# A change to a kernel

A Trainium2 kernel in raw Bass. Each change is traced through the code before it is run; then its result is given, and at the end why.

## The inputs

From the reference program:

~~~python
kernel_name = 'mk_sandwich_d1_jaxref_r4_36db59'
~~~

The reference program's inputs, by name, type and shape:

~~~text
L0_attn_x: float32 [8, 512, 512]
L0_attn_W_dkv: float32 [512, 128]
L0_attn_b_dkv: float32 [128]
L0_attn_W_dq: float32 [512, 128]
L0_attn_b_dq: float32 [128]
L0_attn_W_uk: float32 [128, 0]
L0_attn_b_uk: float32 [0]
L0_attn_W_uv: float32 [128, 512]
L0_attn_b_uv: float32 [512]
L0_attn_W_uq: float32 [128, 0]
L0_attn_b_uq: float32 [0]
L0_attn_W_qr: float32 [128, 512]
L0_attn_b_qr: float32 [512]
L0_attn_W_kr: float32 [512, 512]
L0_attn_b_kr: float32 [512]
L0_attn_W_o: float32 [512, 512]
L0_attn_b_o: float32 [512]
L0_ffn_SU_ug: float32 [512]
L0_ffn_SU_dp: float32 [2048]
L0_ffn_Wscale_ug: float32 [4096]
L0_ffn_Wscale_dp: float32 [512]
L0_ffn_W_up: float32 [2048, 512]
L0_ffn_W_gate: float32 [2048, 512]
L0_ffn_W_down: float32 [512, 2048]
~~~

## The kernel

This version passes the check below. Parts that the changes do not touch are left out, as marked.

~~~python
from contextlib import ExitStack
import numpy as np
import concourse.bass as bass
from concourse import mybir
F32 = mybir.dt.float32
F16 = mybir.dt.float16
U32 = mybir.dt.uint32
ALU = mybir.AluOpType
ACT = mybir.ActivationFunctionType
AX = mybir.AxisListType
RMAX = bass.bass_isa.ReduceOp.max
P = 128
NB, S, D = 8, 512, 512
T = S // P
KT = D // P
NH, DH = 16, 32
HG = P // DH
NG = NH // HG
INTER = 2048
NJ = INTER // P
HALF = 256
STACK = 3 * DH
EPS = 1e-5
PASSES = ((0, 0), (0, 1), (1, 0))
W_TOP = 16.0
D_TOP = 256.0
Q_SHIFT, K_SHIFT = 2.0 ** -17, 2.0 ** -4
V_SHIFT = 2.0 ** -12
MAX_SHIFT = 2.0 ** 15
# ... lines 30 to 36 stand in the diff
        out += [("gate", f), ("up", f)]
        if f >= 2:
            out.append(("down", f - 2))
        if f == NJ + 2:
            out += [("fin", 0, 0), ("fin", 0, 1)]
    return out + [("down", 2 * NJ - 2), ("down", 2 * NJ - 1), ("fin", 1, 0), ("fin", 1, 1)]
FILL = (
    "01010102021101000002",
    "0101001001001001001100010010010010001001001001100",
    "0101001001001001001100010010010010001001001001100",
    "0101001001001001001100010010010010001001001001100",
    "01010010010010010011000101001001001001001001102",
    "01020200002020210",
)
def att_steps():
    start = [("x", 0), ("x", 1), ("xn", 0), ("xn", 1), ("ln1", 0), ("x", 2), ("ln1", 1), ("x", 3), ("xn", 2), ("xn", 3),
             ("ln1", 2), ("ln1", 3), ("c", 1), ("c", 0), ("v", 0), ("v", 1), ("v", 2), ("v", 3), ("proj", 0, 0), ("proj", 0, 1)]
    groups = []
    for g in range(NG):
        out = [("stack", g, w, j) for w in range(2) for j in range(2)]
# ... lines 57 to 73 left out
def weave(plan, ffn, ahead):
# ... lines 75 to 80 left out
    for step in plan:
# ... lines 82 to 84 left out
        elif isinstance(step, int):
# ... lines 86 to 94 left out
BOTH = weave(PLAN, FFN, AHEAD)
HEAD = [(d, s) for d, s in BOTH if d == 0]
REST = [(0, s) for s in FFN[AHEAD:]]
ITEMS = [s for s in ATT if s[0] in ("ln1", "c", "v", "proj", "stack", "smax", "maxrow", "st", "o", "ln2")]
ITEM = {s: n for n, s in enumerate(ITEMS)}
IPB = len(ITEMS) // 2
assert len(ITEMS) % 2 == 0
SCRATCH = [s for s in ATT if s[0] in ("xn", "proj", "norm", "on")]
SCR = {s: n for n, s in enumerate(SCRATCH)}
NS = len(SCRATCH)
NST = NG * 2 * T * 2
NAV = NG * 2 * T
def setup_block(nc, a, ps, ps16, sem, sb, w):
    with ExitStack() as stage:
        def tmp(name, shape, dt=F32):
            return sb(name, shape, dt, stage)
        scale = w["scale"]
        nat = [tmp("nat0", [P, NJ, D]), tmp("nat1", [P, NJ, D])]
        fly = tmp("fly", [P, 2048])
# ... lines 114 to 123 stand in the diff
        ws_up = tmp("ws_up", [P, NJ])
        ws_gate = tmp("ws_gate", [P, NJ])
        ws_dp = tmp("ws_dp", [P, KT])
        prod = tmp("prod", [P, NJ])
        m_own = tmp("m_own", [P, C_N])
        m_all = tmp("m_all", [P, C_N])
        m_bias = tmp("m_bias", [P, 8])
        bound = tmp("bound", [P, C_N])
        inv = tmp("inv", [P, C_N])
        one = tmp("one", [P, 8])
# ... lines 134 to 146 stand in the diff
        s_whi, s_wlo = sem("s_whi"), sem("s_wlo")
# ... lines 148 to 164 stand in the diff
            sp.dma_start(attr[:, A_KR:A_KR + KT, :], a["W_kr"].rearrange("(k p) n -> p k n", p=P)).then_inc(s_attw, 16)
            sp.dma_start(attr[:, A_O:A_O + KT, :], a["W_o"].rearrange("(k p) n -> p k n", p=P)).then_inc(s_attw, 16)
            sp.dma_start(attr[:, A_DQ, :].rearrange("p (k n) -> p k n", k=KT),
                         a["W_dq"].rearrange("(k p) n -> p k n", p=P)).then_inc(s_attw, 16)
            sp.dma_start(attr[:, A_DKV, :].rearrange("p (k n) -> p k n", k=KT),
                         a["W_dkv"].rearrange("(k p) n -> p k n", p=P)).then_inc(s_attw, 16)
            sp.dma_start(attr[:, A_QR, :], a["W_qr"]).then_inc(s_attw, 16)
            sp.dma_start(attr[:, A_UV, :], a["W_uv"]).then_inc(s_attw, 16)
            for m, (name, s) in enumerate((("W_up", s_up), ("W_gate", s_gate))):
                src = a[name].rearrange("(i p) n -> p i n", p=P)
# ... lines 175 to 181 stand in the diff
        def _(pool):
            nc.gpsimd.memset(ident32[:], 0.0).then_inc(s_pool, 1)
            nc.gpsimd.memset(w["ident"][:], 0.0).then_inc(s_pool, 1)
            pool.wait_ge(s_pool, 2)
# ... lines 186 to 212 stand in the diff
                sc.dma_start(dst, a[name].partition_broadcast(P)).then_inc(s_bias, 16)
            small = [(b_uv_col[:], a["b_uv"].rearrange("(k p) -> p k", p=P)),
                     (c_raw[:, 0:1], a["b_dq"].rearrange("(p o) -> p o", o=1)),
                     (c_raw[:, 1:2], a["b_dkv"].rearrange("(p o) -> p o", o=1)),
                     (su_ug[:], a["SU_ug"].rearrange("(k p) -> p k", p=P)),
                     (su_dp[:], a["SU_dp"].rearrange("(k p) -> p k", p=P)),
                     (ws_up[:], a["Wscale_ug"][0:INTER].rearrange("(k p) -> p k", p=P)),
                     (ws_gate[:], a["Wscale_ug"][INTER:2 * INTER].rearrange("(k p) -> p k", p=P)),
                     (ws_dp[:], a["Wscale_dp"].rearrange("(k p) -> p k", p=P)),
                     (w["rope"][:], a["rope"].rearrange("i (t p) d -> p i t d", p=P)),
# ... lines 223 to 231 stand in the diff
                nonlocal hp
                for i in range(n_tiles):
                    sc.wait_ge(s_hp, hp + 1)
# ... lines 235 to 242 stand in the diff
                        if tc >= 4:
# ... lines 244 to 270 stand in the diff
                done += len(stages(m))
                pe.wait_ge(s_add, done)
                pe.wait_ge(s_sub, done)
                for q in range(4):
                    if tr >= 4:
                        pe.wait_ge(s_tc, tr - 3)
                    for i in range(4):
                        blk = (i * 4 + q) if m < 2 else (q * 4 + i)
                        mm = nc.tensor.transpose(ps[:, tr % 4, i * P:(i + 1) * P], natural(m, c)[:, blk * P:(blk + 1) * P],
                                                 ident32[:])
                    mm.then_inc(s_tp, 1)
                    tr += 1
# ... lines 283 to 288 stand in the diff
                                         start=True, stop=True).then_inc(s_hp, 1)
                        hp += 1
# ... lines 291 to 297 stand in the diff
        def _(dve):
            chain = [0]
            def link(ins):
                chain[0] += 1
                ins.then_inc(s_own, 1)
                dve.wait_ge(s_own, chain[0])
            ts, tt_, stt = nc.vector.tensor_scalar, nc.vector.tensor_tensor, nc.vector.scalar_tensor_tensor
            def biggest(out_, in_, ax=AX.X):
                link(nc.vector.tensor_reduce(out_, in_, ax, ALU.max, apply_absolute_value=True))
            link(nc.vector.memset(w["ones"][:], 1.0))
            for pick, rows, value in ((w["pick_q"], (0, 64), ROW_SHIFT), (w["pick_k"], (32, 96), 1.0)):
                link(nc.vector.memset(pick[:], 0.0))
                for r in rows:
                    link(nc.vector.memset(pick[r:r + 1, :], value))
            link(nc.vector.memset(m_own[:], 0.0))
            link(nc.vector.memset(one[:], 1.0))
            dve.wait_ge(s_small, 16 * 10)
            dve.wait_ge(s_bias, 16 * 3)
            for k in range(KT):
                link(ts(b_uv_rep[:, k, :], had[:], 0.0, b_uv_col[:, k:k + 1], ALU.mult, ALU.add))
            nc.vector.memset(one[:], 1.0).then_inc(s_bo, 1)
            link(tt_(prod[:], ws_up[:], ws_gate[:], ALU.mult))
            link(tt_(prod[:], prod[:], su_dp[:], ALU.mult))
            dve.wait_ge(s_attw, 16 * 6)
            for col, lo, n in ((C_KR, A_KR, KT), (C_O, A_O, KT), (C_DQ, A_DQ, 1), (C_DKV, A_DKV, 1), (C_QR, A_QR, 1),
                               (C_UV, A_UV, 1)):
# ... lines 324 to 340 stand in the diff
                link(ts(bound[:, cs], bound[:, cs], 1e-30, None, ALU.max))
                link(ts(bound[:, cs].bitcast(U32), bound[:, cs].bitcast(U32), 0x7F800000, None, ALU.bitwise_and))
                link(nc.vector.reciprocal(inv[:, cs], bound[:, cs]))
# ... lines 344 to 351 stand in the diff
                     op0=ALU.mult, op1=ALU.max))
            scale_of(C_KR, W_TOP)
            link(ts(m_bias[:, 2:3], m_bias[:, 1:2], sc1(C_DQ), 2.0 ** -22, ALU.mult, ALU.mult))
            link(tt_(bound[:, C_QR:C_QR + 1], m_bias[:, 2:3], m_all[:, C_QR:C_QR + 1], ALU.max))
            scale_of(C_QR, W_TOP)
# ... lines 357 to 381 stand in the diff
            bias_rows(w["bias_qk"], b512[:, 0, :], (32, 96), sc1(C_KR), 1.0)
            bias_rows(w["bias_qk"], b512[:, 1, :], (0, 64), m_bias[:, 6:7], 1.0)
            link(ts(m_bias[:, 7:8], m_bias[:, 4:5], sc1(C_O), None, ALU.mult))
            bias_rows(w["bias_o"], bo, (0, 64), m_bias[:, 7:8], 1.0 / ROW_SHIFT)
            link(ts(w["eps_y"][:], m_bias[:, 7:8], m_bias[:, 7:8], EPS, ALU.mult, ALU.mult))
            link(ts(w["exp_scale"][:], bound[:, C_DQ:C_DQ + 1], bound[:, C_QR:C_QR + 1], 1.0 / W_TOP ** 2,
                    ALU.mult, ALU.mult))
# ... lines 389 to 404 stand in the diff
                for i in range(n_tiles):
                    hi, lo = dst(i)
                    dve.wait_ge(s_whi, hp + 1)
                    stt(out=lo, in0=ps[:, 4 + hp % 4, :], scalar=fac(i), in1=hi, op0=ALU.mult,
                        op1=ALU.subtract).then_inc(s_wlo, 1)
                    hp += 1
            def up_low(m, c):
# ... lines 412 to 443 stand in the diff
    with ctx:
        def sb(name, shape, dt, where=ctx):
            return where.enter_context(nc.sbuf_tensor(name, shape, dt))
        def sem(name):
            return ctx.enter_context(nc.semaphore(name))
        ps = ctx.enter_context(nc.psum_tensor("ps", [P, 8, 512], F32))
        ps16 = ps[:].bitcast(F16)
        att_w = sb("att_w", [P, A_N, 2, 512], F16)
        up_w = sb("up_w", [P, KT, 2, INTER], F16)
        gate_w = sb("gate_w", [P, KT, 2, INTER], F16)
        down_w = sb("down_w", [P, NJ, 2, D], F16)
        att_raw = att_w[:].rearrange("p a b n -> p (a b n)").bitcast(F32).rearrange("p (a n) -> p a n", a=A_N)
        down_raw = down_w[:].rearrange("p a b n -> p (a b n)").bitcast(F32).rearrange("p (a n) -> p a n", a=NJ)
        bias_qk = sb("bias_qk", [P, 512], F16)
        bias_o = sb("bias_o", [P, 512], F16)
        pick_q = sb("pick_q", [P, P], F16)
        pick_k = sb("pick_k", [P, P], F16)
        ident = sb("ident", [P, P], F16)
        ones = sb("ones", [P, DH], F16)
        rope = sb("rope", [P, 4, T, DH], F32)
        scale = sb("scale", [P, C_N], F32)
# ... lines 465 to 467 left out
        eps_f = sb("eps_f", [P, 1], F32)
        half_gate = sb("half_gate", [P, NJ], F32)
        mhalf = sb("mhalf", [P, 1], F32)
        setup_block(nc, a, ps, ps16, sem, sb, dict(
            att_w=att_w, up_w=up_w, gate_w=gate_w, down_w=down_w, att_raw=att_raw, down_raw=down_raw,
            bias_qk=bias_qk, bias_o=bias_o, pick_q=pick_q, pick_k=pick_k, ident=ident, ones=ones, rope=rope,
            scale=scale, c_bias=c_bias, exp_scale=exp_scale, eps_y=eps_y, eps_f=eps_f,
            half_gate=half_gate, mhalf=mhalf))
        xt = sb("xt", [P, 2, D], F32)
        scr = sb("scr", [P, 2, D], F32)
        nhl = sb("nhl", [P, 2, D], F16)
        xT = sb("xT", [P, 2, KT, S], F16)
        cT = sb("cT", [P, 2, 2, S], F16)
        tok = sb("tok", [P, 2, T, HG, STACK], F16)
        mtok = sb("mtok", [P, T, HG, DH], F16)
        kT = sb("kT", [P, HG, S], F16)
        qT = sb("qT", [P, HG, S], F16)
        v = sb("v", [P, T, 2, D], F16)
        p32 = sb("p32", [P, 2, 512], F32)
        pr = sb("pr", [P, 2, 2, HG, HALF], F16)
        oT = sb("oT", [P, NG, 2, S], F16)
        x2T = sb("x2T", [P, 2, KT, S], F16)
        act = sb("act", [P, 2, HALF], F32)
        hid = sb("hid", [P, 2, 2, HALF], F16)
        yt = sb("yt", [P, 2, D], F32)
# ... lines 493 to 505 left out
        work = [ps[:, 0, :], ps[:, 1, :]]
        work16 = [ps16[:, 0, :], ps16[:, 1, :]]
        o_acc, den_acc = ps[:, 2, :], ps[:, 3, :]
        ffn_ps = [ps[:, 4, :], ps[:, 5, :]]
        down_ps = [ps[:, 6, :], ps[:, 7, :]]
        credit = {}
        def counted(name, per_batch):
            s = sem(name)
# ... lines 514 to 550 left out
        init_own = sem("init_own")
        primed = sem("primed")
        tok_init = sem("tok_init")
# ... lines 554 to 560 left out
        def run(eng, parts):
            def steps(b, plan):
                for delta, step in plan:
                    if step[0] in parts:
                        parts[step[0]](b + delta, *step[1:])
# ... lines 566 to 570 left out
        def _(sp):
            for s, n in credit.values():
                sp.sem_inc(s, n)
            sp.sem_inc(primed, 1)
# ... lines 575 to 577 left out
            def load_x(b, r):
                k = r % 2
                if r < 2:
                    sp.wait_ge(*of(ln2_norm, T, b - 1, T - 2 + r))
                    sp.wait_ge(*of(y_out[k], 16 * T // 2, b - 1, 16 * T // 2 - 1))
                elif r < T + 2:
                    sp.wait_ge(*of(ln1_norm, T, b, r - 2))
                else:
                    sp.wait_ge(*of(ln2_norm, T, b, r - 2 - T))
                    sp.wait_ge(*of(y_out[k], 16 * T // 2, b, 15))
                sp.dma_start(xt[:, k, :], x_v[b, r % T]).then_inc(x_in[k], 16)
# ... lines 589 to 594 left out
            def oy(b, t):
                sp.wait_ge(*of(y_ready, T, b, t))
                sp.dma_start(y_v[b, t], xt[:, t % 2, :]).then_inc(y_out[t % 2], 16)
# ... lines 598 to 600 left out
            def gate(b, f):
                if f % NJ == 8:
                    for tt in range(2):
                        n = 2 * (f // NJ) + tt
                        sp.wait_ge(*of(y_out[tt], 16 * T // 2, b, 16 * (n // 2) + 15))
                        sp.wait_ge(*of(out_done[tt], 16 * T // 2, b, 16 * (n // 2) - 1))
                        sp.dma_start(yt[:, tt, :], y_v[b, n]).then_inc(y_in[tt], 16)
            def fin(b, hf, tt):
                sp.wait_ge(*of(fin_done, T, b, 2 * hf + tt))
                sp.dma_start(out_v[b, 2 * hf + tt], yt[:, tt, :]).then_inc(out_done[tt], 16)
            run(sp, dict(x=x, proj=proj, oy=oy, on=on, gate=gate, fin=fin))
            for k in range(2):
                sp.wait_ge(*of(out_done[k], 16 * T // 2, NB - 1, 16 * T // 2 - 1))
                sp.wait_ge(*of(y_out[k], 16 * T // 2, NB - 1, 16 * T // 2 - 1))
        @block.tensor
        def _(pe):
            pe.wait_ge(primed, 1)
            pe.wait_ge(tok_init, 3)
            def item(b, step, *after):
                k = bank(step)
                pe.wait_ge(freed[k], (b + 1) * IPB + ITEM[step] // 2)
                other = [ITEM[s] // 2 + 1 for s in after if bank(s) != k]
                if other:
                    pe.wait_ge(freed[1 - k], (b + 1) * IPB + max(other))
                return k
            def transposes(b, step, split):
                k = item(b, step)
                pe.wait_ge(*of(scr_free, NS, b, SCR[split]))
                for part in range(2):
                    for kt in range(KT):
                        col = (part * KT + kt) * P
                        mm = nc.tensor.transpose(work16[k][:, col:col + P], nhl[:, part, kt * P:(kt + 1) * P], ident[:])
                mm.then_inc(filled[k], 1)
# ... lines 634 to 637 left out
            def c(b, w):
                step = ("c", w)
                k = item(b, step, ("ln1", T - 2), ("ln1", T - 1))
                for kt in range(KT):
                    for n, (pw, px) in enumerate(PASSES):
                        mm = nc.tensor.matmul(work[k], att_w[:, A_DQ + w, pw, kt * P:(kt + 1) * P], xT[:, px, kt, :],
                                              start=kt == n == 0, stop=kt == KT - 1 and n == 2)
                mm.then_inc(filled[k], 1)
            def v_(b, t):
                step = ("v", t)
                k = item(b, step, ("c", 1))
                for n, (pc, pw) in enumerate(PASSES):
                    mm = nc.tensor.matmul(work[k], cT[:, 1, pc, t * P:(t + 1) * P], att_w[:, A_UV, pw, :],
                                          start=n == 0, stop=n == 2)
                mm.then_inc(filled[k], 1)
            def proj(b, g, w):
# ... lines 654 to 660 left out
                for t in range(T):
                    for kt in range(KT if w == 0 else 1):
                        for pa, pw in PASSES:
                            lhs = xT[:, pa, kt, t * P:(t + 1) * P] if w == 0 else cT[:, 0, pa, t * P:(t + 1) * P]
                            tile = A_KR + kt if w == 0 else A_QR
                            mm = nc.tensor.matmul(work[k][:, t * P:(t + 1) * P], lhs, att_w[:, tile, pw, cols],
                                                  start=False, stop=True, skip_group_check=True)
                mm.then_inc(filled[k], 1)
            def stack(b, g, w, j):
# ... lines 670 to 672 left out
                for hh in range(2):
                    for t in range(T):
                        col = (hh * T + t) * P
                        mm = nc.tensor.transpose(work16[k][0:STACK, col:col + P], tok[:, w, t, 2 * j + hh, :], ident[:])
                mm.then_inc(filled[k], 1)
# ... lines 678 to 682 left out
            def maxrow(b, g, j):
# ... lines 684 to 686 left out
                for hh in range(2):
                    for t in range(T):
                        col = (hh * T + t) * P
                        mm = nc.tensor.transpose(work16[k][STACK:P, col:col + P], mtok[:, t, 2 * j + hh, :], ident[:])
                mm.then_inc(filled[k], 1)
            def st(b, g, u, j):
# ... lines 693 to 695 left out
                for hh in range(2):
                    mm = nc.tensor.matmul(work[k][:, hh * HALF:(hh + 1) * HALF], kT[:, 2 * j + hh, kt * P:(kt + 1) * P],
                                          qT[:, 2 * j + hh, qh * HALF:(qh + 1) * HALF], start=True, stop=True)
                mm.then_inc(filled[k], 1)
            def av(b, g, u):
# ... lines 701 to 709 left out
                for i, (pv, pp) in enumerate(PASSES):
# ... lines 711 to 715 left out
                for pp in range(2):
                    for h in range(HG):
                        mm = nc.tensor.matmul(den_acc[h * DH:(h + 1) * DH, q], ones[:], pr[:, n % 2, pp, h, :],
                                              start=u == 0 and pp == 0, stop=True, skip_group_check=True)
                mm.then_inc(av_done, 1)
            def o(b, t):
# ... lines 722 to 725 left out
                for g in range(NG):
                    for n, (po, pw) in enumerate(PASSES):
                        mm = nc.tensor.matmul(work[k], oT[:, g, po, t * P:(t + 1) * P], att_w[:, A_O + g, pw, :],
                                              start=False, stop=g == NG - 1 and n == 2)
                mm.then_inc(filled[k], 1)
            def down(b, f):
                hf, j = divmod(f, NJ)
                pe.wait_ge(*of(h_lo, 2 * NJ, b, f))
                for tt in range(2):
                    if j == 0:
                        pe.wait_ge(*of(fin_done, T, b, 2 * hf + tt - 2))
                    for n, (ph, pw) in enumerate(PASSES):
                        mm = nc.tensor.matmul(down_ps[tt], hid[:, f % 2, ph, tt * P:(tt + 1) * P], down_w[:, j, pw, :],
                                              start=j == n == 0, stop=j == NJ - 1 and n == 2)
                mm.then_inc(down_done, 1)
            def product(b, f, half, weights):
                hf, j = divmod(f, NJ)
                for kt in range(KT):
                    for n, (pw, px) in enumerate(PASSES):
                        mm = nc.tensor.matmul(ffn_ps[f % 2][:, half * HALF:(half + 1) * HALF],
                                              weights[:, kt, pw, j * P:(j + 1) * P],
                                              x2T[:, px, kt, hf * HALF:(hf + 1) * HALF],
                                              start=kt == n == 0, stop=kt == KT - 1 and n == 2)
                return mm
            def gate(b, f):
# ... lines 751 to 755 left out
                product(b, f, 0, gate_w)
            def up(b, f):
                product(b, f, 1, up_w).then_inc(f_filled, 1)
            run(pe, dict(ln1=ln1, ln2=ln2, c=c, v=v_, proj=proj, stack=stack, smax=smax, maxrow=maxrow,
                         st=st, av=av, o=o, gate=gate, up=up, down=down))
        @block.scalar
        def _(sc):
            sc.wait_ge(primed, 1)
            sc.wait_ge(tok_init, 3)
            def got(b, step):
                k = bank(step)
                sc.wait_ge(filled[k], fill(b, step))
                return k
            def high(out_, in_, b, step):
                nc.scalar.activation(out_, in_, ACT.Copy).then_inc(part_hi, 1)
# ... lines 771 to 774 left out
            def normed_high(b, t, name, ready):
                sc.wait_ge(*of(ready, T, b, t))
                s, delta = before[name, t]
                sc.wait_ge(filled[bank(s)], fill(b + delta, s))
# ... lines 779 to 787 left out
            def v_(b, t):
                k = got(b, ("v", t))
                sc.wait_ge(*of(av_done, NAV, b - 1, NAV - 1))
                nc.scalar.activation(v[:, t, 0, :], work[k], ACT.Copy, scale=V_SHIFT).then_inc(cv_hi, 1)
            def proj(b, g, w):
                sc.wait_ge(*of(rope_sum, 2 * NG, b, 2 * g + w))
                s, bb = (("stack", g - 1, w, 1), b) if g else (("stack", NG - 1, w, 1), b - 1)
                sc.wait_ge(filled[bank(s)], fill(bb, s))
                dst = tok[:, w].rearrange("p t h (r d) -> p (t h) r d", r=3)
                dst = dst[:, :, 0:3:2, :] if w == 0 else dst[:, :, 0:2, :]
                src = scr[:, 0, :].rearrange("p (n r d) -> p n r d", r=1, d=DH).to_broadcast([P, T * HG, 2, DH])
                nc.scalar.activation(dst, src, ACT.Copy).then_inc(part_hi, 1)
            def stack(b, g, w, j):
                step = ("stack", g, w, j)
                k = got(b, step)
                nc.scalar.activation((kT, qT)[w][0:STACK, 2 * j:2 * j + 2, :].rearrange("p h s -> p (h s)"),
                                     work16[k][0:STACK, :], ACT.Copy).then_inc(freed[k], 1)
            def maxrow(b, g, j):
                step = ("maxrow", g, j)
                k = got(b, step)
                nc.scalar.activation(qT[STACK:P, 2 * j:2 * j + 2, :].rearrange("p h s -> p (h s)"),
                                     work16[k][STACK:P, :], ACT.Copy).then_inc(freed[k], 1)
            def st(b, g, u, j):
# ... lines 811 to 813 left out
                sc.wait_ge(*of(p_lo[j], NAV, b, n // 2 - 1))
                nc.scalar.activation(p32[:, j, :], work[k], ACT.Exp, scale=exp_scale[:, 0:1]).then_inc(freed[k], 1)
            def norm(b, g):
                step = ("norm", g)
                sc.wait_ge(*of(o_freed, NG, b, g))
                s = ("o", T - 1)
                sc.wait_ge(filled[bank(s)], fill(b - 1, s))
                high(oT[:, g, 0, :], scr[:, 0, :], b, step)
            def h_high(b, f):
                sc.wait_ge(*of(f_freed, 2 * NJ, b, f))
                sc.wait_ge(*of(down_done, 2 * NJ, b, f - 2))
                nc.scalar.activation(hid[:, f % 2, 0, :], act[:, f % 2, :], ACT.Copy).then_inc(h_hi, 1)
            def up(b, f):
                sc.wait_ge(*of(f_filled, 2 * NJ, b, f))
                sc.wait_ge(*of(h_lo, 2 * NJ, b, f - 2))
                nc.scalar.activation(act[:, f % 2, :], ffn_ps[f % 2][:, 0:HALF], ACT.Tanh,
                                     scale=half_gate[:, f % NJ:f % NJ + 1]).then_inc(tanh_done, 1)
                if f:
                    h_high(b, f - 1)
            def down(b, f):
# ... lines 834 to 838 left out
        def _(dve):
# ... lines 840 to 855 left out
            def stats(b, kind, n, src, st_, mv_, t, eps):
# ... lines 857 to 861 left out
                nc.vector.tensor_scalar(ve[:, row, t:t + 1], mv_[:, t, 1:2], eps, None, ALU.add).then_inc(done, 1)
# ... lines 863 to 866 left out
            def xn(b, t):
# ... lines 868 to 870 left out
                nc.vector.tensor_scalar(scr[:, k, :], xt[:, k, :], mv1[:, t, 0:1], rs[:, 0, t:t + 1],
                                        ALU.subtract, ALU.mult).then_inc(ln1_norm, 1)
            def ln1(b, t):
                k2 = got(b, ("ln1", t))
                nc.vector.tensor_copy(xT[:, :, :, t * P:(t + 1) * P],
                                      work16[k2].rearrange("p (a k n) -> p a k n", a=2, k=KT)).then_inc(freed[k2], 1)
            def c(b, w):
                k = got(b, ("c", w))
                dve.wait_ge(*of(cv_hi, 2 + T, b, w))
                nc.vector.scalar_tensor_tensor(out=cT[:, w, 1, :], in0=work[k], scalar=c_bias[:, w:w + 1],
                                               in1=cT[:, w, 0, :], op0=ALU.add, op1=ALU.subtract).then_inc(freed[k], 1)
            def v_(b, t):
                k = got(b, ("v", t))
                dve.wait_ge(*of(cv_hi, 2 + T, b, 2 + t))
                nc.vector.scalar_tensor_tensor(out=v[:, t, 1, :], in0=work[k], scalar=V_SHIFT, in1=v[:, t, 0, :],
                                               op0=ALU.mult, op1=ALU.subtract).then_inc(freed[k], 1)
            def proj(b, g, w):
# ... lines 888 to 890 left out
                src = work[k].rearrange("p (t h d) -> p t h d", t=T, h=HG)
# ... lines 892 to 896 left out
            def smax(b, g, h, t):
# ... lines 898 to 900 left out
                if (h, t) == (HG - 1, T - 1):
# ... lines 902 to 905 left out
                    nc.vector.scalar_tensor_tensor(out=mtok[:, :, :, 1], in0=mx[:], scalar=-1.0 / MAX_SHIFT,
                                                   in1=mtok[:, :, :, 0], op0=ALU.mult,
                                                   op1=ALU.subtract).then_inc(neg_max, 1)
            def st(b, g, u, j):
# ... lines 910 to 913 left out
                dst = pr[:, m % 2, :, 2 * j:2 * j + 2, :]
                hi, lo = (dst[:, i].rearrange("p h q -> p (h q)") for i in range(2))
                nc.vector.tensor_copy(hi, p32[:, j, :]).then_inc(p_hi, 1)
                if j == 1:
                    dve.wait_ge(*of(p_hi, NST, b, 2 * m + 1))
                    nc.vector.tensor_tensor(lo, p32[:, j, :], hi, ALU.subtract).then_inc(p_lo[1], 1)
            def norm(b, g):
# ... lines 921 to 923 left out
                nc.vector.tensor_tensor(scr[:, 0, :], o_acc, scr[:, 0, :], ALU.mult).then_inc(o_freed, 1)
# ... lines 925 to 928 left out
            def oy(b, t):
# ... lines 930 to 935 left out
                nc.vector.scalar_tensor_tensor(out=xt[:, kx, :], in0=work[k], scalar=rs[:, 1, t:t + 1],
                                               in1=xt[:, kx, :], op0=ALU.mult, op1=ALU.add).then_inc(freed[k], 1)
                dve.wait_ge(freed[k], fill(b, step))
                nc.vector.tensor_scalar(xt[:, kx, :], xt[:, kx, :], nmr[:, 1, t:t + 1], None,
                                        ALU.add).then_inc(y_ready, 1)
                dve.wait_ge(*of(y_ready, T, b, t))
                stats(b, "y", t, xt[:, kx, :], st3, mv3, t, EPS)
            def on(b, t):
# ... lines 944 to 946 left out
                nc.vector.tensor_scalar(scr[:, kx, :], xt[:, kx, :], mv3[:, t, 0:1], rs[:, 2, t:t + 1],
                                        ALU.subtract, ALU.mult).then_inc(ln2_norm, 1)
            def ln2(b, t):
# ... lines 950 to 952 left out
                nc.vector.tensor_copy(x2T[:, :, :, t * P:(t + 1) * P],
                                      work16[k].rearrange("p (a k n) -> p a k n", a=2, k=KT)).then_inc(freed[k], 1)
            def up(b, f):
# ... lines 956 to 959 left out
                nc.vector.scalar_tensor_tensor(out=act[:, k, :], in0=ffn_ps[k][:, HALF:2 * HALF], scalar=H_SHIFT,
                                               in1=act[:, k, :], op0=ALU.mult, op1=ALU.mult).then_inc(f_freed, 1)
            def fin(b, hf, tt):
# ... lines 963 to 972 left out
                nc.vector.tensor_scalar(yt[:, tt, :], yt[:, tt, :], nmr[:, 3, n:n + 1], None,
                                        ALU.add).then_inc(fin_done, 1)
# ... lines 975 to 977 left out
        def _(pool):
# ... lines 979 to 983 left out
            def low(b, step, out_, in_, hi):
                pool.wait_ge(*of(part_hi, NS, b, SCR[step]))
                nc.gpsimd.tensor_tensor(out_, in_, hi, ALU.subtract).then_inc(scr_free, 1)
# ... lines 987 to 996 left out
            def proj(b, g, w):
# ... lines 998 to 1003 left out
                nc.gpsimd.tensor_tensor(a1[:, :, 1, :], a1[:, :, 1, :], a2[:, :, 0, :], ALU.add).then_inc(rope_sum, 1)
                pool.wait_ge(*of(part_hi, NS, b, SCR[s]))
                dst = tok[:, w].rearrange("p t h (r d) -> p (t h) r d", r=3)
                nc.gpsimd.tensor_tensor(dst[:, :, 1 + w, :], scr[:, 0, :].rearrange("p (n d) -> p n d", d=DH),
                                        dst[:, :, 0, :], ALU.subtract).then_inc(scr_free, 1)
            def st(b, g, u, j):
# ... lines 1010 to 1013 left out
                dst = pr[:, m % 2, :, 0:2, :]
                nc.gpsimd.tensor_tensor(dst[:, 1].rearrange("p h q -> p (h q)"), p32[:, 0, :],
                                        dst[:, 0].rearrange("p h q -> p (h q)"), ALU.subtract).then_inc(p_lo[0], 1)
            def norm(b, g):
                low(b, ("norm", g), oT[:, g, 1, :], scr[:, 0, :], oT[:, g, 0, :])
            def h_low(b, f):
                pool.wait_ge(*of(h_hi, 2 * NJ, b, f))
                nc.gpsimd.tensor_tensor(hid[:, f % 2, 1, :], act[:, f % 2, :], hid[:, f % 2, 0, :],
                                        ALU.subtract).then_inc(h_lo, 1)
# ... lines 1023 to 1025 left out
            def down(b, f):
# ... lines 1027 to 1034 left out
def constants():
# ... lines 1036 to 1040 left out
    had = np.ones((1, 1), np.float32)
    while had.shape[0] < P:
        had = np.block([[had, had], [had, -had]])
# ... lines 1044 to 1058 left out
~~~

## The check

Each version is built for the chip and then run in the instruction-level simulator with its race detector on. The run must end, and the outputs must be finite and agree with the reference within bounds. A version can fail by a data race, a semaphore race, a deadlock, NaN or inf, wrong values, a read of memory that it has not written, or a refusal by the build. The simulator fills memory that was never written with NaN and refuses most reads of bytes that still belong to an earlier tile.

## Change 1, to the kernel above

~~~diff
--- before.py
+++ after.py
@@ -30,7 +30,7 @@
 H_SHIFT = 2.0 ** -14
 ROW_SHIFT = 2.0 ** 12
 A_KR, A_O, A_DQ, A_DKV, A_QR, A_UV, A_N = 0, 4, 8, 9, 10, 11, 12
-(C_DQ, C_DKV, C_QR, C_KR, C_UV, C_O, C_UP, C_GATE, C_DOWN, C_SU, C_PROD, C_N) = range(12)
+(C_DQ, C_DKV, C_QR, C_KR, C_UV, C_O, C_UP, C_GATE, C_DOWN, C_SU, C_PROD, C_CB, C_N) = range(13)
 def ffn_steps():
     out = []
     for f in range(2 * NJ):
@@ -114,10 +114,11 @@
         hadT = tmp("hadT", [P, 2048])
         ident32 = tmp("ident32", [P, P])
         had = tmp("had", [P, P])
-        b512 = hadT[:, 0:1024].rearrange("p (i n) -> p i n", n=512)
-        bo = fly[:, 0:512]
+        room = w["gate_w"][:].rearrange("p a b n -> p (a b n)").bitcast(F32)
+        b512 = room[:, 0:1024].rearrange("p (i n) -> p i n", n=512)
+        bo = room[:, 1024:1536]
         b_uv_col = tmp("b_uv_col", [P, KT])
-        b_uv_rep = fly[:, 512:1024].rearrange("p (k n) -> p k n", k=KT)
+        b_uv_rep = room[:, 1536:2048].rearrange("p (k n) -> p k n", k=KT)
         c_raw = tmp("c_raw", [P, 2])
         su_ug = tmp("su_ug", [P, KT])
         su_dp = tmp("su_dp", [P, NJ])
@@ -134,13 +135,15 @@
         up_f = tmp("up_f", [P, KT])
         gate_f = tmp("gate_f", [P, KT])
         down_f = tmp("down_f", [P, NJ])
-        split32 = hadT[:, 1024:2048].rearrange("p (i n) -> p i n", n=512)
+        split32 = fly[:, 0:1024].rearrange("p (i n) -> p i n", n=512)
+        parts = room[:, 2048:2560]
         s_attw, s_bias, s_small = sem("s_attw"), sem("s_bias"), sem("s_small")
         s_up, s_gate, s_down = sem("s_up"), sem("s_gate"), sem("s_down")
         s_own = sem("s_own")
         s_pool = sem("s_pool")
+        s_upmax = sem("s_upmax")
         s_max, s_maxall = sem("s_max"), sem("s_maxall")
-        s_bo, s_bo_used = sem("s_bo"), sem("s_bo_used")
+        s_bo, s_scales = sem("s_bo"), sem("s_scales")
         s_scaled, s_hi, s_lo = sem("s_scaled"), sem("s_hi"), sem("s_lo")
         s_add, s_sub = sem("s_add"), sem("s_sub")
         s_tp, s_tc, s_hp = sem("s_tp"), sem("s_tc"), sem("s_hp")
@@ -148,17 +151,20 @@
         s_factors = sem("s_factors")
         s_dscaled = sem("s_dscaled")
         attr = w["att_raw"]
+        down = w["down_raw"].rearrange("p a n -> p (a n)")
+        down_t = nat[0]
         CH = 4
         chunks = [(m, c) for m in range(3) for c in range(CH)]
         def natural(m, c):
-            return nat[m % 2][:, 4 * c:4 * c + 4, :].rearrange("p i n -> p (i n)")
+            if m == 2:
+                return down[:, c * INTER:(c + 1) * INTER]
+            return nat[m][:, 4 * c:4 * c + 4, :].rearrange("p i n -> p (i n)")
         def stages(m):
             return [(1, 2), (2, 1)] if m < 2 else [(1, 8), (2, 4), (4, 2), (8, 1)]
         def halves(t, m, h):
             n = 2048 // (2 * h * P)
             r = t.rearrange("p (n r q) -> p n r q", n=n, r=2)
             return r[:, :, 0, :], r[:, :, 1, :]
-        n_tr = 0
         block = stage.enter_context(nc.Block())
         @block.sync
         def _(sp):
@@ -175,7 +181,6 @@
                 for c in range(CH):
                     sp.dma_start(nat[m][:, 4 * c:4 * c + 4, :], src[:, 4 * c:4 * c + 4, :]).then_inc(s, 16)
             src = a["W_down"].rearrange("(o p) n -> p o n", p=P)
-            sp.wait_ge(s_tp, CH * 4)
             for c in range(CH):
                 sp.dma_start(natural(2, c), src[:, c, :]).then_inc(s_down, 16)
         @block.gpsimd
@@ -186,27 +191,40 @@
             for t in (ident32, w["ident"]):
                 nc.gpsimd.affine_select(out=t[:], in_=t[:], compare_op=ALU.not_equal, fill=1.0, base=0,
                                         pattern=[[-1, P]], channel_multiplier=1).then_inc(s_pool, 1)
+            k = 0
+            def differences(m):
+                nonlocal k
+                for c in range(CH):
+                    if m < 2:
+                        pool.wait_ge((s_up, s_gate)[m], 16 * CH)
+                    if k == 0:
+                        pool.wait_ge(s_upmax, 1)
+                    for i, (h, _) in enumerate(stages(m)):
+                        src, dst = (natural(m, c), fly[:]) if i % 2 == 0 else (fly[:], natural(m, c))
+                        if k:
+                            pool.wait_ge(s_add, k)
+                            pool.wait_ge(s_sub, k)
+                        x0, x1 = halves(src, m, h)
+                        nc.gpsimd.tensor_tensor(halves(dst, m, h)[1], x0, x1, ALU.subtract).then_inc(s_sub, 1)
+                        k += 1
+            differences(0)
             pool.wait_ge(s_max, 1)
             nc.gpsimd.partition_all_reduce(m_all[:, 0:C_N], m_own[:, 0:C_N], P, RMAX).then_inc(s_maxall, 1)
-            k = 0
-            for n, (m, c) in enumerate(chunks):
-                if m == 2 and c == 0:
-                    pool.wait_ge(s_max, 2)
-                    nc.gpsimd.partition_all_reduce(m_all[:, C_DOWN:C_DOWN + 1], m_own[:, C_DOWN:C_DOWN + 1], P,
-                                                   RMAX).then_inc(s_maxall, 1)
-                pool.wait_ge((s_up, s_gate, s_dscaled)[m], 16 * CH if m < 2 else c + 1)
-                for i, (h, _) in enumerate(stages(m)):
-                    src, dst = (natural(m, c), fly[:]) if i % 2 == 0 else (fly[:], natural(m, c))
-                    if i:
-                        pool.wait_ge(s_add, k)
-                    elif n:
-                        pool.wait_ge(s_add, k)
-                    if k == 0:
-                        pool.wait_ge(s_bo_used, 1)
-                    x0, x1 = halves(src, m, h)
-                    nc.gpsimd.tensor_tensor(halves(dst, m, h)[1], x0, x1, ALU.subtract).then_inc(s_sub, 1)
-                    k += 1
+            differences(1)
+            pool.wait_ge(s_add, k)
+            pool.wait_ge(s_scales, 1)
+            for n in range(A_N):
+                col = C_KR if n < A_O else C_O if n < A_DQ else {A_DQ: C_DQ, A_DKV: C_DKV, A_QR: C_QR, A_UV: C_UV}[n]
+                if n == 0:
                     pool.wait_ge(s_sub, k)
+                nc.gpsimd.tensor_scalar(split32[:, n % 2, :], attr[:, n, :], scale[:, col:col + 1], None,
+                                        ALU.mult).then_inc(s_scaled, 1)
+                pool.wait_ge(s_scaled, n + 1)
+                pool.wait_ge(s_hi, n + 1)
+                nc.gpsimd.tensor_tensor(w["att_w"][:, n, 1, :], split32[:, n % 2, :], w["att_w"][:, n, 0, :],
+                                        ALU.subtract).then_inc(s_lo, 1)
+            pool.wait_ge(s_lo, A_N)
+            differences(2)
         @block.scalar
         def _(sc):
             for dst, name in ((b512[:, 0, :], "b_kr"), (b512[:, 1, :], "b_qr"), (bo, "b_o")):
@@ -223,9 +241,10 @@
                      (had[:], a["had"])]
             for dst, src in small:
                 sc.dma_start(dst, src, allow_slow_non_contiguous=True).then_inc(s_small, 16)
-            for n in range(A_N):
-                sc.wait_ge(s_scaled, n + 1)
-                nc.scalar.activation(w["att_w"][:, n, 0, :], split32[:, n % 2, :], ACT.Copy).then_inc(s_hi, 1)
+            sc.wait_ge(s_down, 16 * CH)
+            sc.wait_ge(s_small, 16 * 10)
+            for c in range(CH):
+                nc.scalar.activation(natural(2, c), natural(2, c), ACT.Copy, scale=ws_dp[:, c:c + 1]).then_inc(s_dscaled, 1)
             hp = 0
             tc = 0
             def rotated(n_tiles, fac, dst):
@@ -235,8 +254,13 @@
                     nc.scalar.activation(dst(i)[0], ps[:, 4 + hp % 4, :], ACT.Copy, scale=fac(i)).then_inc(s_whi, 1)
                     hp += 1
             sc.wait_ge(s_factors, 1)
-            sc.wait_ge(s_lo, A_N)
             for n, (m, c) in enumerate(chunks):
+                if n == 2:
+                    for i in range(A_N):
+                        sc.wait_ge(s_scaled, i + 1)
+                        nc.scalar.activation(w["att_w"][:, i, 0, :], split32[:, i % 2, :], ACT.Copy).then_inc(s_hi, 1)
+                if n == 4:
+                    sc.wait_ge(s_scales, 1)
                 for q in range(4):
                     sc.wait_ge(s_tp, tc + 1)
                     if m < 2:
@@ -244,27 +268,23 @@
                             sc.wait_ge(s_hp, tc - 3)
                         dst = hadT[:, q * 512:(q + 1) * 512]
                     else:
-                        if tc == 32:
-                            sc.wait_ge(s_wlo, 32)
-                        dst = w["down_raw"][:, 4 * q:4 * q + 4, c * P:(c + 1) * P]
+                        dst = down_t[:, 4 * q:4 * q + 4, c * P:(c + 1) * P]
                     src = ps[:, tc % 4, :] if m < 2 else ps[:, tc % 4, :].rearrange("p (i n) -> p i n", i=4)
                     nc.scalar.activation(dst, src, ACT.Copy).then_inc(s_tc, 1)
                     tc += 1
                 if m < 2:
                     wt, f = ((w["up_w"], up_f), (w["gate_w"], gate_f))[m]
                     rotated(4, lambda i: f[:, i:i + 1], lambda i: (wt[:, i, 0, c * 512:(c + 1) * 512],))
-            sc.wait_ge(s_factors, 2)
             rotated(NJ, lambda i: down_f[:, i:i + 1], lambda i: (w["down_w"][:, i, 0, :],))
         @block.tensor
         def _(pe):
             pe.wait_ge(s_attw, 16 * 6)
             pe.wait_ge(s_bo, 1)
             for k in range(KT):
-                mm = nc.tensor.matmul(ps[:, 0, :], b_uv_rep[:, k, :], attr[:, A_O + k, :], start=k == 0, stop=k == KT - 1)
+                mm = nc.tensor.matmul(ps[:, 7, :], b_uv_rep[:, k, :], attr[:, A_O + k, :], start=k == 0, stop=k == KT - 1)
             mm.then_inc(s_bo, 1)
             pe.wait_ge(s_pool, 4)
             pe.wait_ge(s_small, 16 * 10)
-            pe.wait_ge(s_bo_used, 1)
             tr = hp = 0
             done = 0
             for m, c in chunks:
@@ -283,6 +303,8 @@
                 if m < 2:
                     for q in range(4):
                         pe.wait_ge(s_tc, tr - 3 + q)
+                        if hp == 3:
+                            pe.wait_ge(s_scales, 1)
                         if hp >= 4:
                             pe.wait_ge(s_wlo, hp - 3)
                         nc.tensor.matmul(ps[:, 4 + hp % 4, :], had[:], hadT[:, q * 512:(q + 1) * 512],
@@ -291,7 +313,7 @@
             for i in range(NJ):
                 pe.wait_ge(s_tc, 48)
                 pe.wait_ge(s_wlo, hp - 3)
-                nc.tensor.matmul(ps[:, 4 + hp % 4, :], had[:], w["down_raw"][:, i, :],
+                nc.tensor.matmul(ps[:, 4 + hp % 4, :], had[:], down_t[:, i, :],
                                  start=True, stop=True).then_inc(s_hp, 1)
                 hp += 1
         @block.vector
@@ -324,17 +346,29 @@
                 biggest(m_own[:, col:col + 1], attr[:, lo:lo + n, :].rearrange("p k n -> p (k n)"))
             biggest(m_own[:, C_SU:C_SU + 1], su_ug[:])
             biggest(m_own[:, C_PROD:C_PROD + 1], prod[:])
+            biggest(m_own[:, C_CB:C_CB + 1], c_raw[:])
             for i in range(2):
                 biggest(m_bias[:, i:i + 1], b512[:, i, :])
+            k = 0
+            def sums(m, c):
+                nonlocal k
+                for i, (h, _) in enumerate(stages(m)):
+                    src, dst = (natural(m, c), fly[:]) if i % 2 == 0 else (fly[:], natural(m, c))
+                    dve.wait_ge(s_sub, k)
+                    dve.wait_ge(s_add, k)
+                    x0, x1 = halves(src, m, h)
+                    tt_(halves(dst, m, h)[0], x0, x1, ALU.add).then_inc(s_add, 1)
+                    k += 1
             dve.wait_ge(s_up, 16 * CH)
             biggest(m_own[:, C_UP:C_UP + 1], nat[0][:].rearrange("p i n -> p (i n)"))
-            biggest(m_own[:, C_DOWN:C_DOWN + 1], c_raw[:])
+            nc.vector.memset(one[:], 1.0).then_inc(s_upmax, 1)
+            for c in range(CH):
+                sums(0, c)
             dve.wait_ge(s_gate, 16 * CH)
-            chain[0] += 1
-            nc.vector.tensor_reduce(m_own[:, C_GATE:C_GATE + 1], nat[1][:].rearrange("p i n -> p (i n)"), AX.X, ALU.max,
-                                    apply_absolute_value=True).then_inc(s_own, 1)
-            dve.wait_ge(s_own, chain[0])
-            nc.vector.tensor_copy(bound[:, 0:1], one[:, 0:1]).then_inc(s_max, 1)
+            biggest(m_own[:, C_GATE:C_GATE + 1], nat[1][:].rearrange("p i n -> p (i n)"))
+            dve.wait_ge(s_dscaled, CH)
+            biggest(m_own[:, C_DOWN:C_DOWN + 1], down)
+            nc.vector.memset(one[:], 1.0).then_inc(s_max, 1)
             dve.wait_ge(s_maxall, 1)
             def scale_of(col, top):
                 cs = slice(col, col + 1)
@@ -344,8 +378,17 @@
                 link(ts(scale[:, cs], inv[:, cs], top, None, ALU.mult))
             def sc1(col):
                 return scale[:, col:col + 1]
+            for col, other in ((C_UP, C_SU), (C_GATE, C_SU), (C_DOWN, C_PROD)):
+                link(tt_(bound[:, col:col + 1], m_all[:, col:col + 1], m_all[:, other:other + 1], ALU.mult))
+                scale_of(col, D_TOP if col == C_DOWN else W_TOP)
+            for f, src, col, n in ((up_f, su_ug, C_UP, D), (gate_f, su_ug, C_GATE, D), (down_f, prod, C_DOWN, INTER)):
+                link(ts(f[:], src[:], sc1(col), float(n) ** -0.5, ALU.mult, ALU.mult))
+            nc.vector.memset(one[:], 1.0).then_inc(s_factors, 1)
+            link(ts(m_bias[:, 2:3], sc1(C_UP), sc1(C_GATE), sc1(C_DOWN), ALU.mult, ALU.mult))
+            link(ts(m_bias[:, 2:3], m_bias[:, 2:3], 2.0 * H_SHIFT, None, ALU.mult))
+            link(ts(w["eps_f"][:], m_bias[:, 2:3], m_bias[:, 2:3], EPS, ALU.mult, ALU.mult))
             for col in (C_DQ, C_DKV):
-                link(stt(out=bound[:, col:col + 1], in0=m_all[:, C_DOWN:C_DOWN + 1], scalar=1.0 / D,
+                link(stt(out=bound[:, col:col + 1], in0=m_all[:, C_CB:C_CB + 1], scalar=1.0 / D,
                          in1=m_all[:, col:col + 1], op0=ALU.mult, op1=ALU.max))
                 scale_of(col, W_TOP)
             link(stt(out=bound[:, C_KR:C_KR + 1], in0=m_bias[:, 0:1], scalar=1.0 / D, in1=m_all[:, C_KR:C_KR + 1],
@@ -357,25 +400,19 @@
             link(nc.vector.tensor_copy(bound[:, C_UV:C_UV + 1], m_all[:, C_UV:C_UV + 1]))
             scale_of(C_UV, W_TOP)
             dve.wait_ge(s_bo, 2)
-            link(tt_(bo, bo, ps[:, 0, :], ALU.add))
+            link(tt_(bo, bo, ps[:, 7, :], ALU.add))
             biggest(m_bias[:, 3:4], bo)
             link(ts(m_bias[:, 4:5], sc1(C_DKV), sc1(C_UV), V_SHIFT, ALU.mult, ALU.mult))
             link(ts(m_bias[:, 5:6], m_bias[:, 3:4], m_bias[:, 4:5], 2.0 ** -22, ALU.mult, ALU.mult))
             link(tt_(bound[:, C_O:C_O + 1], m_bias[:, 5:6], m_all[:, C_O:C_O + 1], ALU.max))
             scale_of(C_O, W_TOP)
-            for col in (C_UP, C_GATE):
-                link(tt_(bound[:, col:col + 1], m_all[:, col:col + 1], m_all[:, C_SU:C_SU + 1], ALU.mult))
-                scale_of(col, W_TOP)
-            for f, col in ((up_f, C_UP), (gate_f, C_GATE)):
-                link(ts(f[:], su_ug[:], sc1(col), float(D) ** -0.5, ALU.mult, ALU.mult))
-            nc.vector.memset(one[:], 1.0).then_inc(s_factors, 1)
             link(tt_(w["c_bias"][:], c_raw[:], scale[:, C_DQ:C_DKV + 1], ALU.mult))
             def bias_rows(dst, src, rows, factor1, factor2):
                 link(ts(src, src, factor1, factor2, ALU.mult, ALU.mult))
-                link(nc.vector.tensor_copy(split32[:, 0, 0:256].bitcast(F16), src))
-                link(tt_(split32[:, 0, 256:512].bitcast(F16), src, split32[:, 0, 0:256].bitcast(F16), ALU.subtract))
+                link(nc.vector.tensor_copy(parts[:, 0:256].bitcast(F16), src))
+                link(tt_(parts[:, 256:512].bitcast(F16), src, parts[:, 0:256].bitcast(F16), ALU.subtract))
                 for r, half in zip(rows, range(2)):
-                    link(nc.vector.tensor_copy(dst[r:r + 1, :], split32[r:r + 1, 0, 256 * half:256 * half + 256].bitcast(F16)))
+                    link(nc.vector.tensor_copy(dst[r:r + 1, :], parts[r:r + 1, 256 * half:256 * half + 256].bitcast(F16)))
             link(nc.vector.memset(w["bias_qk"][:], 0.0))
             link(nc.vector.memset(w["bias_o"][:], 0.0))
             link(ts(m_bias[:, 6:7], sc1(C_DQ), sc1(C_QR), 1.0 / ROW_SHIFT, ALU.mult, ALU.mult))
@@ -389,16 +426,7 @@
             link(ts(w["exp_scale"][:], w["exp_scale"][:], bound[:, C_KR:C_KR + 1],
                     1.0 / (W_TOP * Q_SHIFT * K_SHIFT * DH ** 0.5), ALU.mult, ALU.mult))
             link(ts(w["half_gate"][:], ws_gate[:], bound[:, C_GATE:C_GATE + 1], 0.5 / W_TOP, ALU.mult, ALU.mult))
-            nc.vector.memset(one[:], 1.0).then_inc(s_bo_used, 1)
-            hi_n = 0
-            for n in range(A_N):
-                col = C_KR if n < A_O else C_O if n < A_DQ else {A_DQ: C_DQ, A_DKV: C_DKV, A_QR: C_QR, A_UV: C_UV}[n]
-                ts(split32[:, n % 2, :], attr[:, n, :], sc1(col), None, ALU.mult).then_inc(s_scaled, 1)
-                dve.wait_ge(s_scaled, n + 1)
-                dve.wait_ge(s_hi, n + 1)
-                nc.vector.tensor_tensor(w["att_w"][:, n, 1, :], split32[:, n % 2, :], w["att_w"][:, n, 0, :],
-                                        ALU.subtract).then_inc(s_lo, 1)
-            k = 0
+            nc.vector.memset(one[:], 1.0).then_inc(s_scales, 1)
             hp = 0
             def rotated_low(n_tiles, fac, dst):
                 nonlocal hp
@@ -412,32 +440,12 @@
                 wt, f = ((w["up_w"], up_f), (w["gate_w"], gate_f))[m]
                 cols = slice(c * 512, (c + 1) * 512)
                 rotated_low(4, lambda i: f[:, i:i + 1], lambda i: (wt[:, i, 0, cols], wt[:, i, 1, cols]))
-            for n, (m, c) in enumerate(chunks):
-                if m == 2 and c == 0:
-                    dve.wait_ge(s_down, 16 * CH)
-                    for cc in range(CH):
-                        link(ts(natural(2, cc), natural(2, cc), ws_dp[:, cc:cc + 1], None, ALU.mult))
-                    biggest(m_own[:, C_DOWN:C_DOWN + 1], nat[0][:].rearrange("p i n -> p (i n)"))
-                    nc.vector.memset(one[:], 1.0).then_inc(s_max, 1)
-                    dve.wait_ge(s_maxall, 2)
-                    link(tt_(bound[:, C_DOWN:C_DOWN + 1], m_all[:, C_DOWN:C_DOWN + 1], m_all[:, C_PROD:C_PROD + 1],
-                             ALU.mult))
-                    scale_of(C_DOWN, D_TOP)
-                    link(ts(down_f[:], prod[:], sc1(C_DOWN), float(INTER) ** -0.5, ALU.mult, ALU.mult))
-                    link(ts(m_bias[:, 2:3], sc1(C_UP), sc1(C_GATE), sc1(C_DOWN), ALU.mult, ALU.mult))
-                    link(ts(m_bias[:, 2:3], m_bias[:, 2:3], 2.0 * H_SHIFT, None, ALU.mult))
-                    link(ts(w["eps_f"][:], m_bias[:, 2:3], m_bias[:, 2:3], EPS, ALU.mult, ALU.mult))
-                    nc.vector.memset(one[:], 1.0).then_inc(s_factors, 1)
-                    nc.vector.memset(m_bias[:], 1.0).then_inc(s_dscaled, CH)
-                for i, (h, _) in enumerate(stages(m)):
-                    src, dst = (natural(m, c), fly[:]) if i % 2 == 0 else (fly[:], natural(m, c))
-                    dve.wait_ge(s_sub, k)
-                    dve.wait_ge(s_add, k)
-                    x0, x1 = halves(src, m, h)
-                    tt_(halves(dst, m, h)[0], x0, x1, ALU.add).then_inc(s_add, 1)
-                    k += 1
-                if 1 <= n and chunks[n - 1][0] < 2:
-                    up_low(*chunks[n - 1])
+            for m in range(2):
+                for c in range(CH):
+                    if m == 1 and c == 0:
+                        dve.wait_ge(s_lo, A_N)
+                    sums(m + 1, c)
+                    up_low(m, c)
             rotated_low(NJ, lambda i: down_f[:, i:i + 1], lambda i: (w["down_w"][:, i, 0, :], w["down_w"][:, i, 1, :]))
 def program(nc, a, out, y_dram):
     ctx = ExitStack()
~~~

### Trace

1. Hunks, in order.
 - Column C_CB is added, so C_N = 13.
 - b512, bo, b_uv_rep and a new `parts` move into `room`, a float32 view of gate_w. split32 moves to fly[:, 0:1024].
 - s_bo_used goes; s_upmax and s_scales come.
 - W_down now loads straight into down_raw, without its s_tp wait. down_t = nat[0] takes the transposed down.
 - GpSimd: `differences(m)` is split in three, and the att_w scaling and low halves move here from the Vector queue (s_scaled, s_lo).
 - Scalar: scales down by ws_dp (s_dscaled). Its att_w high halves move to n == 2, and a wait on s_scales stands at n == 4.
 - Tensor: the b_uv product goes to bank 7, with an s_scales wait at hp == 3.
 - Vector: `sums(0, c)` comes early, factors come early, s_scales ends the constants, and the closing loop is sums(m + 1, c) then up_low(m, c).

2. Columns. m_own, m_all, bound, inv and scale are all allocated with C_N, so column 11 exists. `biggest(m_own[:, C_CB:C_CB + 1], c_raw[:])` writes it before s_max, and C_DOWN now belongs to down alone. `scale[:, C_DQ:C_DKV + 1]` still spans two columns.

3. Does the data in `room` get overwritten while in use? gate_w is first written by Scalar at n = 4, after `sc.wait_ge(s_scales, 1)`. s_scales is raised after the last bias_rows, whose steps are linked through s_own. The Tensor read of b_uv_rep precedes s_bo = 2, which Vector awaits earlier. The sizes fit: room holds 8192 float32 per partition and 2560 are used. The new home is safe.

4. down: the DMA fills 4 × 2048 float32, exactly 8192. Scalar waits `s_down, 16 * CH` and s_small, then scales in place; Vector waits `s_dscaled, CH` before its maximum. GpSimd reaches down only after s_max, which follows that. Removing the s_tp wait is consistent, because the load no longer targets nat[0].

5. nat[0] as down_t: Scalar writes it from tc = 32 on, after `s_tp, 33`. Tensor's matmuls and transposes of m = 0 precede that transpose on its queue, and the skill page on TensorE states that MATMULs complete in program order. Matmuls on down_t wait `s_tc, 48`. No overlap with old W_up data remains.

6. Bank 7: the b_uv product sits there until Vector's `tt_(bo, bo, ps[:, 7, :], ALU.add)`. The first rotated matmul into bank 7 is hp = 3, held by s_scales. Banks 0 to 3 are for transposes, so no meeting there.

7. First butterfly passes. Two stages per chunk, so sums(0, 0..3) raise s_add to 8 and differences(0) raises s_sub to 8. At k = 0 GpSimd waits s_upmax, raised after Vector's maximum of nat[0]. At k = 1 each waits for both counters at 1. This runs through: Vector needs s_sub ≥ 7 at its last stage, GpSimd supplies it before s_max. Then Vector waits for s_gate, s_dscaled = 4, and sends s_max; GpSimd answers s_maxall; Vector goes on to s_factors and s_scales. Tensor's b_uv product needs only s_attw and s_bo, so s_scales is reached.

8. Now GpSimd runs `differences(1)` with k from 8 to 15, and after it `pool.wait_ge(s_add, k)` with k = 16. Only then does its loop over A_N raise s_scaled, the sole source of that semaphore since the old Vector loop is removed. Which sums supply s_add 9 to 16? sums(1, c) in the closing loop, two per c.

9. Vector's closing loop, m = 0:
 - c = 0: sums(1, 0) gives s_add = 10, then up_low(0, 0) waits s_whi 1 to 4.
 - c = 1: sums(1, 1) gives s_add = 12, then up_low(0, 1) waits s_whi 5 to 8.
 - c = 2: sums(1, 2) gives s_add = 14, then up_low(0, 2) waits s_whi 9 to 12.
 - c = 3: sums(1, 3) would give 15 and 16.
 The wait is `dve.wait_ge(s_whi, hp + 1)`, with hp counting four per up_low.

10. Scalar side. chunks is (0,0), (0,1), (0,2), (0,3), (1,0) and so on. Iterations n = 0 and n = 1 each end in rotated(4, ...), raising s_whi to 4 and to 8. Are these reachable? Tensor's chunk 0 needs s_add and s_sub = 2; at hp = 4 it needs s_wlo = 1, which up_low(0, 0) gives. Chunk 1 likewise. So s_whi gets to 8.

11. At n = 2 Scalar first runs `sc.wait_ge(s_scaled, i + 1)` from i = 0, before it evacuates any transpose of chunk (0, 2) and before rotated raises s_whi to 9. Does something give s_scaled = 1 at this point? Only GpSimd, after s_add = 16.

12. GpSimd at chunk (1, 3): with k = 14 it waits s_add 14 and s_sub 14, which hold, and raises s_sub to 15. With k = 15 it waits s_add 15. That comes from sums(1, 3), which stands after up_low(0, 2) on Vector's in-order stream.

13. The circle: Vector waits s_whi = 9 from Scalar; Scalar waits s_scaled = 1 from GpSimd; GpSimd waits s_add = 15 from Vector. Could a different schedule avoid it? Each is a blocking wait in one engine's own instruction stream, and no other instruction raises these counters. s_whi is raised only in rotated, s_add only in sums. Tensor cannot help: its hp = 8 matmul in any case needs Scalar's copies of the chunk into hadT.

14. Remaining places, briefly. The s_lo wait at m = 1, c = 0 and the split32 use of fly after s_add = 16 and s_sub = 16 are ordered, but are never reached. The moved GpSimd operands are all in SBUF, so its ban on PSUM is kept. The Scalar scale of down uses a [P, 1] operand, which the skill page on ScalarE allows.

15. Weighing: memory reuse before the stall closes on printed lines: room on s_scales, bank 7 on the hp == 3 wait, down on s_dscaled. The three-engine circle of step 13 is met on every schedule, with s_add = 14, s_whi = 8 and s_scaled = 0. The forecast is that the setup block stops there and the run never ends.

Verdict before the run: it deadlocks (chance of passing: 3 in 100).

### Result

The version deadlocked.

~~~text
DeadlockException: Deadlock detected!
simulate(): machine quiescent with 21 timeline(s) still parked — deadlock:
  core 0 I-1208: parked on SemWait { wait: SyncWait { sync_type: semaphore, id: 121, ant_name: Some("s_whi"), wait_mode: sem_ge_imm, wait_value: Some(9), wait_reg: None }, receive_overhead_ns: 7 }
  core 0 I-1354: parked on SemWait { wait: SyncWait { sync_type: semaphore, id: 97, ant_name: Some("barrier_Pool_Activation_PE_DVE_SP_release"), wait_mode: sem_ge_imm, wait_value: Some(1), wait_reg: None }, receive_overhead_ns: 0 }
  core 0 I-136: parked on SemWait { wait: SyncWait { sync_type: semaphore, id: 116, ant_name: Some("s_add"), wait_mode: sem_ge_imm, wait_value: Some(15), wait_reg: None }, receive_overhead_ns: 8 }
  core 0 I-297: parked on SemWait { wait: SyncWait { sync_type: semaphore, id: 113, ant_name: Some("s_scaled"), wait_mode: sem_ge_imm, wait_value: Some(1), wait_reg: None }, receive_overhead_ns: 8 }
[cut]
~~~

## Trying a fix

Step 13 found it: the message's s_whi at 9, s_scaled at 1 and s_add at 15 are its Vector, Scalar and GpSimd waits. `if n == 2:` set it off. Scalar must finish chunk (0, 2) first, so the att_w loop belongs at n == 3. The message is cut.

~~~diff
--- before.py
+++ after.py
@@ -256,5 +256,5 @@
             sc.wait_ge(s_factors, 1)
             for n, (m, c) in enumerate(chunks):
-                if n == 2:
+                if n == 3:
                     for i in range(A_N):
                         sc.wait_ge(s_scaled, i + 1)
~~~

With n == 3, Scalar has raised s_whi to 12, so up_low(0, 2) ends and sums(1, 3) brings s_add to 16 while GpSimd brings s_sub to 16. The A_N loop then runs to s_lo = 12, which Vector awaits only after up_low(0, 3). No count or buffer changes. What remains is a fault in the moved GpSimd work or the reused memory that the stall hid; the printed waits order both. Chance of passing: 87 in 100.

The patched version passed the check.

The patch cures the circle, and the run confirms in the simulator that the reused memory and the moved GpSimd work hid no second fault; it was not run on a chip. It gives up only starting the `att_w` copies one chunk earlier. "Scalar must finish chunk (0, 2) first" is too strong: by the counts, placing `sums(1, 3)` before `up_low(0, 2)` on Vector would do too, though no run tested that.

## Why change 1 failed

The rule comes from the code: a wait blocks its engine's stream, so what it awaits may not stand, through other engines, behind that same wait. Before the change, Vector scaled the attention weights in its own loop, ahead of its closing loop, and Scalar made the high copies before its chunk loop, so neither of those loops waited on a count that a chunk loop raises.

A chip would hang as well: the Trainium skill's page on debugging hangs names an unsatisfiable set of semaphore waits as a usual cause.

The trace in hindsight. Step 13 decided it, on the counts of steps 8 to 12, which hold when recounted: k runs from 8 to 15 in `differences(1)`, and each chunk of m = 0 adds four to the count of `rotated`. Step 1 miscounts `C_N`: `range(13)` ends at 12, so `C_N` is 12, not 13. Column 11, on which step 2 relies, still exists, and nothing else in the trace depends on the number. The failing run stopped before the later accesses of steps 3, 5 and 14. The patched version reaches them and passed without altering the `room` views, the bank 7 product, `down_t` or `split32` in `fly`, which supports those closings in the simulator. The trace named no second fault, and none showed.

To carry over. When work guarded by semaphores moves to another engine's queue, or to another place in its own, write each engine's waits in order with counter values, up to the last wait of the moved work. Check that no engine waits on a count whose producer stands behind a wait on that engine's own later step.
